# A change to a kernel

A Trainium2 kernel in Tile. Each change is traced through the code before it is run; then its result is given, and at the end why.

## The kernel

This version passes the check below.

~~~python
from contextlib import ExitStack
import concourse.bass as bass
import concourse.tile as tile
from concourse import mybir
from concourse._compat import with_exitstack
from concourse.masks import make_identity
F32 = mybir.dt.float32
I32 = mybir.dt.int32
AF = mybir.ActivationFunctionType
ALU = mybir.AluOpType
AX = mybir.AxisListType
P = 128
D = 256
NC_ = D // P
NH = 16
DH = D // NH
HB = P // DH
HID = 512
NM = HID // P
NE = 8
NG = 2
EPG = NE // NG
BB = 2
EPS = 1e-5
MASKED = -1.0e30
ALL_MASKED = -1.0e29
@with_exitstack
def kernel_body(
    ctx: ExitStack,
    tc: tile.TileContext,
    x: bass.AP,
    kv: bass.AP,
    kvT: bass.AP,
    mask: bass.AP,
    g_xattn: bass.AP,
    g_ffn: bass.AP,
    wT: bass.AP,
    b_o: bass.AP,
    w_inT: bass.AP,
    w1T: bass.AP,
    w_outT: bass.AP,
    w2T: bass.AP,
    wrT: bass.AP,
    b_r: bass.AP,
    out: bass.AP,
):
    nc = tc.nc
    NBLK, SK = kv.shape[0], kv.shape[1]
    TB = x.shape[0] // NBLK
    NT = TB // P
    QT = NT // BB
    VW = DH + 1
    NR = NG + NE
    cpool = ctx.enter_context(tc.tile_pool(name="const", bufs=1))
    p1 = ctx.enter_context(tc.tile_pool(name="p1", bufs=1))
    p2 = ctx.enter_context(tc.tile_pool(name="p2", bufs=2))
    p3 = ctx.enter_context(tc.tile_pool(name="p3", bufs=3))
    p4 = ctx.enter_context(tc.tile_pool(name="p4", bufs=4))
    ps_sc = ctx.enter_context(tc.tile_pool(name="ps_sc", bufs=1, space=bass.MemoryType.PSUM))
    ps_t = ctx.enter_context(tc.tile_pool(name="ps_t", bufs=2, space=bass.MemoryType.PSUM))
    ps_mm = ctx.enter_context(tc.tile_pool(name="ps_mm", bufs=4, space=bass.MemoryType.PSUM))
    x_v = x.rearrange("(n t p) d -> n p t d", p=P, t=NT)
    out_v = out.rearrange("(n p) d -> n p d", p=P)
    def load(i):
        s = {"i": i}
        s["x"] = p2.tile([P, NT, D], F32, tag="x", name=f"x_{i}")
        nc.sync.dma_start(s["x"], x_v[i])
        s["kT"] = p2.tile([P, BB, NC_, SK], F32, tag="kT", name=f"kT_{i}")
        nc.sync.dma_start(s["kT"], kvT[i])
        s["v"] = p2.tile([SK, BB, D], F32, tag="v", name=f"v_{i}")
        nc.sync.dma_start(s["v"], kv[i])
        s["mi"] = p2.tile([P, BB, SK], I32, tag="mi", name=f"mi_{i}")
        nc.sync.dma_start(s["mi"], mask[i].partition_broadcast(P))
        return s
    first = load(0)
    tgx = cpool.tile([P, 1], F32, tag="tgx", name="tgx")
    tgf = cpool.tile([P, 1], F32, tag="tgf", name="tgf")
    bo = cpool.tile([P, D], F32, tag="bo", name="bo")
    rb = cpool.tile([P, NR], F32, tag="rb", name="rb")
    wo_sb = cpool.tile([P, NC_, D], F32, tag="wo_sb", name="wo_sb")
    wr_sb = cpool.tile([P, NC_, NR], F32, tag="wr_sb", name="wr_sb")
    win_sb = cpool.tile([P, NC_, 2 * HID], F32, tag="win_sb", name="win_sb")
    w1_sb = cpool.tile([P, NC_, 2 * HID], F32, tag="w1_sb", name="w1_sb")
    wout_sb = cpool.tile([P, NM, D], F32, tag="wout_sb", name="wout_sb")
    w2_sb = cpool.tile([P, NM, NE * D], F32, tag="w2_sb", name="w2_sb")
    nc.scalar.dma_start(tgx, g_xattn.partition_broadcast(P))
    nc.scalar.dma_start(tgf, g_ffn.partition_broadcast(P))
    nc.scalar.dma_start(bo, b_o.partition_broadcast(P))
    nc.scalar.dma_start(rb, b_r.partition_broadcast(P))
    nc.scalar.dma_start(wo_sb, wT.rearrange("(c p) o -> p c o", p=P))
    nc.scalar.dma_start(wr_sb, wrT.rearrange("(c p) o -> p c o", p=P))
    nc.scalar.dma_start(win_sb, w_inT.rearrange("(c p) f -> p c f", p=P))
    nc.scalar.dma_start(w1_sb, w1T.rearrange("(c p) f -> p c f", p=P))
    nc.scalar.dma_start(wout_sb, w_outT.rearrange("(m p) o -> p m o", p=P))
    for m in range(NM):
        nc.scalar.dma_start(w2_sb[:, m, :], w2T[m * P : (m + 1) * P, :])
    ident = cpool.tile([P, P], F32, tag="ident", name="ident")
    make_identity(nc, ident)
    nhalf = cpool.tile([P, NT], F32, tag="nhalf", name="nhalf")
    nc.gpsimd.memset(nhalf, -0.5)
    hmask = cpool.tile([P, HB], F32, tag="hmask", name="hmask")
    nc.gpsimd.memset(hmask, 1.0)
    nc.gpsimd.affine_select(
        out=hmask, in_=hmask, compare_op=ALU.is_ge, fill=0.0,
        base=0, pattern=[[-DH, HB]], channel_multiplier=1,
    )
    nc.gpsimd.affine_select(
        out=hmask, in_=hmask, compare_op=ALU.is_ge, fill=0.0,
        base=DH - 1, pattern=[[DH, HB]], channel_multiplier=-1,
    )
    cmask = cpool.tile([P, QT, SK], F32, tag="cmask", name="cmask")
    nc.gpsimd.memset(cmask, 0.0)
    nc.gpsimd.affine_select(
        out=cmask, in_=cmask, compare_op=ALU.is_ge, fill=MASKED,
        base=0, pattern=[[P, QT], [-1, SK]], channel_multiplier=1,
    )
    low = cpool.tile([P, EPG, EPG], F32, tag="low", name="low")
    nc.gpsimd.memset(low, 1.0)
    nc.gpsimd.affine_select(
        out=low, in_=low, compare_op=ALU.is_gt, fill=0.0,
        base=0, pattern=[[1, EPG], [-1, EPG]], channel_multiplier=0,
    )
    nc.scalar.activation(tgx, tgx, AF.Tanh)
    nc.scalar.activation(tgf, tgf, AF.Tanh)
    nc.vector.tensor_scalar_mul(bo, bo, tgx)
    def stats(st, src, t):
        bn = p3.tile([P, 6], F32, tag="bn", name="bn")
        nc.vector.bn_stats(bn, src)
        nc.vector.bn_aggr(st[:, t, :], bn)
    def rstd_of(st, name):
        ve = p2.tile([P, NT], F32, tag="ve", name=f"ve_{name}")
        nc.vector.tensor_scalar_add(ve, st[:, :, 1], EPS)
        rs = p2.tile([P, NT], F32, tag="rs", name=f"rs_{name}")
        nc.gpsimd.tensor_tensor(rs, ve, nhalf, ALU.pow)
        return rs
    def norm_transpose(src, st, rs, dst, t):
        xn = p2.tile([P, D], F32, tag="xn", name="xn")
        nc.vector.tensor_scalar(
            xn, src, st[:, t, 0:1], rs[:, t : t + 1], ALU.subtract, ALU.mult
        )
        pt = ps_t.tile([P, 512], F32, tag="ps_t", name="pt")
        for c in range(NC_):
            nc.tensor.transpose(pt[:, c * P : (c + 1) * P], xn[:, c * P : (c + 1) * P], ident)
        nc.scalar.copy(
            dst[:, :, t * P : (t + 1) * P], pt[:, :D].rearrange("p (c q) -> p c q", c=NC_)
        )
    def pre(s):
        i = s["i"]
        s["kbd"] = []
        s["va"] = []
        for b in range(BB):
            kbd = p3.tile([P, NC_, HB, SK], F32, tag="kbd", name=f"kbd_{i}_{b}")
            for c in range(NC_):
                nc.gpsimd.tensor_tensor(
                    kbd[:, c],
                    s["kT"][:, b, c, :].unsqueeze(1).to_broadcast([P, HB, SK]),
                    hmask.unsqueeze(2).to_broadcast([P, HB, SK]),
                    ALU.mult,
                )
            s["kbd"].append(kbd)
            va = p4.tile([SK, NH, VW], F32, tag="va", name=f"va_{i}_{b}")
            nc.gpsimd.memset(va[:, :, DH:VW], 1.0)
            nc.gpsimd.tensor_copy(
                va[:, :, 0:DH], s["v"][:, b, :].rearrange("k (h d) -> k h d", d=DH)
            )
            s["va"].append(va)
        pad = p1.tile([P, BB, SK], F32, tag="pad", name=f"pad_{i}")
        nc.vector.tensor_scalar(pad, s["mi"], 1.0, MASKED, ALU.is_equal, ALU.mult)
        s["mb"] = p2.tile([P, BB, QT, SK], F32, tag="mb", name=f"mb_{i}")
        for b in range(BB):
            nc.vector.tensor_tensor(
                s["mb"][:, b], cmask, pad[:, b].unsqueeze(1).to_broadcast([P, QT, SK]), ALU.add
            )
        st = p2.tile([P, NT, 2], F32, tag="st", name=f"st_{i}")
        for t in range(NT):
            stats(st, s["x"][:, t, :], t)
        rs = rstd_of(st, f"a{i}")
        s["x1"] = p2.tile([P, NT, D], F32, tag="x1", name=f"x1_{i}")
        s["st2"] = p2.tile([P, NT, 2], F32, tag="st2", name=f"st2_{i}")
        s["qT"] = p1.tile([P, NC_, TB], F32, tag="qT", name=f"qT_{i}")
        for t in range(NT):
            yield
            norm_transpose(s["x"][:, t, :], st, rs, s["qT"], t)
        nc.gpsimd.tensor_tensor(
            s["x"], s["x"], bo.unsqueeze(1).to_broadcast([P, NT, D]), ALU.add
        )
        yield
    def scores(s, t, c):
        i, b, qt = s["i"], t // QT, t % QT
        HG = HB // 2
        sc = ps_sc.tile([P, 2, 512], F32, tag="sc", name=f"sc_{i}_{t}_{c}")
        for g in range(2):
            nc.tensor.matmul(
                sc[:, g, : HG * SK],
                lhsT=s["qT"][:, c, t * P : (t + 1) * P],
                rhs=s["kbd"][b][:, c, g * HG : (g + 1) * HG, :].rearrange("p h k -> p (h k)"),
                start=True,
                stop=True,
            )
        pr = p4.tile([P, HB, SK], F32, tag="pr", name=f"pr_{i}_{t}_{c}")
        nc.vector.tensor_tensor(
            pr.rearrange("p (g h) k -> p g h k", g=2),
            sc[:, :, : HG * SK].rearrange("p g (h k) -> p g h k", k=SK),
            s["mb"][:, b, qt, :].unsqueeze(1).unsqueeze(1).to_broadcast([P, 2, HG, SK]),
            ALU.add,
        )
        if c == 0:
            s["mx", t] = p3.tile([P, NC_, HB], F32, tag="mx", name=f"mx_{i}_{t}")
        mx = s["mx", t][:, c, :]
        nc.vector.tensor_reduce(mx, pr, AX.X, ALU.max)
        nc.vector.tensor_tensor(
            pr, pr, mx.unsqueeze(2).to_broadcast([P, HB, SK]), ALU.subtract
        )
        nc.scalar.activation(pr, pr, AF.Exp, scale=DH**-0.5)
        s["pr", t, c] = pr
    def transposed(s, t, c):
        i = s["i"]
        pr = s.pop(("pr", t, c))
        aT = p3.tile([SK, HB, P], F32, tag="aT", name=f"aT_{i}_{t}_{c}")
        HG = HB // 2
        for g in range(2):
            pt = ps_t.tile([P, 512], F32, tag="ps_t", name=f"ptr_{i}_{t}_{c}_{g}")
            for j in range(HG):
                nc.tensor.transpose(pt[:SK, j * P : (j + 1) * P], pr[:, g * HG + j, :], ident)
            dst = aT[:, g * HG : (g + 1) * HG, :].rearrange("k h q -> k (h q)")
            if g == 0:
                nc.scalar.copy(dst, pt[:SK, :])
            else:
                nc.vector.tensor_copy(dst, pt[:SK, :])
        s["aT", t, c] = aT
    def weighted(s, t):
        i, b = s["i"], t // QT
        av = ps_t.tile([P, 512], F32, tag="ps_t", name=f"av_{i}_{t}")
        for h in range(NH):
            nc.tensor.matmul(
                av[:, h * VW : (h + 1) * VW],
                lhsT=s["aT", t, h // HB][:, h % HB, :],
                rhs=s["va"][b][:, h, :],
                start=True,
                stop=True,
            )
        avv = av[:, : NH * VW].rearrange("p (h v) -> p h v", v=VW)
        mx = s["mx", t].rearrange("p c h -> p (c h)")
        rc = p3.tile([P, NH], F32, tag="rc", name=f"rc_{i}_{t}")
        nc.vector.scalar_tensor_tensor(rc, mx, ALL_MASKED, avv[:, :, DH], ALU.is_gt, ALU.mult)
        nc.vector.reciprocal(rc, rc)
        nc.vector.scalar_tensor_tensor(rc, mx, ALL_MASKED, rc, ALU.is_gt, ALU.mult)
        o = p2.tile([P, NH, DH], F32, tag="o", name=f"o_{i}_{t}")
        nc.vector.tensor_tensor(
            o, avv[:, :, 0:DH], rc.unsqueeze(2).to_broadcast([P, NH, DH]), ALU.mult
        )
        s["o", t] = o
    def o_transposed(s, t):
        i = s["i"]
        of = s.pop(("o", t)).rearrange("p h d -> p (h d)")
        pt = ps_t.tile([P, 512], F32, tag="ps_t", name=f"pot_{i}_{t}")
        for c in range(NC_):
            nc.tensor.transpose(pt[:, c * P : (c + 1) * P], of[:, c * P : (c + 1) * P], ident)
        oT = p2.tile([P, D], F32, tag="oT", name=f"oT_{i}_{t}")
        nc.scalar.copy(oT, pt[:, :D])
        s["oT", t] = oT
    def o_proj(s, t):
        i = s["i"]
        oT = s.pop(("oT", t))
        po = ps_t.tile([P, 512], F32, tag="ps_t", name=f"po_{i}_{t}")
        for c in range(NC_):
            nc.tensor.matmul(
                po[:, :D],
                lhsT=oT[:, c * P : (c + 1) * P],
                rhs=wo_sb[:, c, :],
                start=(c == 0),
                stop=(c == NC_ - 1),
            )
        x1 = s["x1"][:, t, :]
        nc.vector.scalar_tensor_tensor(
            x1, po[:, :D], tgx, s["x"][:, t, :], ALU.mult, ALU.add
        )
        stats(s["st2"], x1, t)
    def attend(s):
        for t in range(NT + 1):
            if t < NT:
                scores(s, t, 0)
                yield
            if t > 0:
                weighted(s, t - 1)
                yield
            if t < NT:
                scores(s, t, 1)
                yield
            if t > 0:
                o_transposed(s, t - 1)
                yield
            if t < NT:
                transposed(s, t, 0)
                yield
            if t > 0:
                o_proj(s, t - 1)
                yield
            if t < NT:
                transposed(s, t, 1)
                yield
    def route(s):
        i = s["i"]
        rs = rstd_of(s["st2"], f"f{i}")
        s["xT"] = p1.tile([P, NC_, TB], F32, tag="xT", name=f"xT_{i}")
        for t in range(NT):
            norm_transpose(s["x1"][:, t, :], s["st2"], rs, s["xT"], t)
            yield
        pl = ps_t.tile([P, 512], F32, tag="ps_t", name=f"pl_{i}")
        for t in range(NT):
            for c in range(NC_):
                nc.tensor.matmul(
                    pl[:, t * NR : (t + 1) * NR],
                    lhsT=s["xT"][:, c, t * P : (t + 1) * P],
                    rhs=wr_sb[:, c, :],
                    start=(c == 0),
                    stop=(c == NC_ - 1),
                )
        def small(tag, *shape):
            return p2.tile([P, NT, *shape], F32, tag=tag, name=f"{tag}_{i}")
        V = nc.vector
        lg = small("lg", NR)
        V.tensor_tensor(
            lg,
            pl[:, : NT * NR].rearrange("p (t r) -> p t r", r=NR),
            rb.unsqueeze(1).to_broadcast([P, NT, NR]),
            ALU.add,
        )
        gm = small("gm", 1)
        V.tensor_tensor(gm, lg[:, :, 0:1], lg[:, :, 1:2], ALU.max)
        ge = small("ge", NG)
        V.tensor_tensor(ge, lg[:, :, 0:NG], gm.to_broadcast([P, NT, NG]), ALU.subtract)
        nc.scalar.activation(ge, ge, AF.Exp)
        gs = small("gs", 1)
        V.tensor_tensor(gs, ge[:, :, 0:1], ge[:, :, 1:2], ALU.add)
        sel = small("sel", NG)
        V.tensor_tensor(sel[:, :, 0:1], lg[:, :, 0:1], lg[:, :, 1:2], ALU.is_ge)
        V.tensor_tensor(sel[:, :, 1:2], lg[:, :, 1:2], lg[:, :, 0:1], ALU.is_gt)
        el = small("el", EPG)
        eh = small("eh", EPG)
        V.tensor_tensor(
            el, lg[:, :, NG : NG + EPG], sel[:, :, 0:1].to_broadcast([P, NT, EPG]), ALU.mult
        )
        V.tensor_tensor(
            eh, lg[:, :, NG + EPG : NR], sel[:, :, 1:2].to_broadcast([P, NT, EPG]), ALU.mult
        )
        V.tensor_tensor(el, el, eh, ALU.add)
        em = small("em", 1)
        V.tensor_reduce(em, el, AX.X, ALU.max)
        ex = small("ex", EPG)
        V.tensor_tensor(ex, el, em.to_broadcast([P, NT, EPG]), ALU.subtract)
        nc.scalar.activation(ex, ex, AF.Exp)
        es = small("es", 1)
        V.tensor_reduce(es, ex, AX.X, ALU.add)
        q4 = [P, NT, EPG, EPG]
        ek = el.unsqueeze(2).to_broadcast(q4)
        ej = el.unsqueeze(3).to_broadcast(q4)
        gt = small("gt", EPG, EPG)
        eq = small("eq", EPG, EPG)
        V.tensor_tensor(gt, ek, ej, ALU.is_gt)
        V.tensor_tensor(eq, ek, ej, ALU.is_equal)
        V.tensor_tensor(eq, eq, low.unsqueeze(1).to_broadcast(q4), ALU.mult)
        V.tensor_tensor(gt, gt, eq, ALU.add)
        ahead = small("ahead", EPG)
        V.tensor_reduce(ahead, gt, AX.X, ALU.add)
        V.scalar_tensor_tensor(ex, ahead, 1.5, ex, ALU.is_lt, ALU.mult)
        V.tensor_tensor(es, es, gs, ALU.mult)
        V.reciprocal(es, es)
        V.tensor_scalar_mul(es, es, tgf)
        V.tensor_tensor(ex, ex, es.to_broadcast([P, NT, EPG]), ALU.mult)
        s["w"] = small("w", NG, EPG)
        for g in range(NG):
            V.tensor_tensor(
                s["w"][:, :, g, :],
                ex,
                sel[:, :, g : g + 1].to_broadcast([P, NT, EPG]),
                ALU.mult,
            )
        yield
    def attention(s):
        yield from attend(s)
        yield from route(s)
    def hidden(s):
        i = s["i"]
        s["g"] = p1.tile([P, NM, TB], F32, tag="gT", name=f"gT_{i}")
        s["h"] = p1.tile([P, NM, TB], F32, tag="hT", name=f"hT_{i}")
        for w, dst in ((win_sb, s["g"]), (w1_sb, s["h"])):
            for m in range(NM):
                ab = []
                for half in range(2):
                    ph = ps_mm.tile([P, 512], F32, tag="ps_mm", name=f"ph_{i}_{m}_{half}")
                    f0 = half * HID + m * P
                    for c in range(NC_):
                        nc.tensor.matmul(
                            ph[:, :TB],
                            lhsT=w[:, c, f0 : f0 + P],
                            rhs=s["xT"][:, c, :],
                            start=(c == 0),
                            stop=(c == NC_ - 1),
                        )
                    ab.append(ph)
                sa = p2.tile([P, TB], F32, tag="sa", name=f"sa_{i}_{m}")
                nc.scalar.activation(sa, ab[0][:, :TB], AF.Silu)
                nc.vector.tensor_tensor(dst[:, m, :], sa, ab[1][:, :TB], ALU.mult)
                yield
    def experts(s):
        i = s["i"]
        for t in range(NT):
            acc = p2.tile([P, D], F32, tag="acc", name=f"acc_{i}_{t}")
            py = ps_mm.tile([P, 512], F32, tag="ps_mm", name=f"pys_{i}_{t}")
            for m in range(NM):
                nc.tensor.matmul(
                    py[:, :D],
                    lhsT=s["g"][:, m, t * P : (t + 1) * P],
                    rhs=wout_sb[:, m, :],
                    start=(m == 0),
                    stop=(m == NM - 1),
                )
            nc.vector.scalar_tensor_tensor(
                acc, py[:, :D], tgf, s["x1"][:, t, :], ALU.mult, ALU.add
            )
            yield
            for e in range(0, NE, 2):
                py = ps_mm.tile([P, 512], F32, tag="ps_mm", name=f"py_{i}_{t}_{e}")
                for m in range(NM):
                    nc.tensor.matmul(
                        py,
                        lhsT=s["h"][:, m, t * P : (t + 1) * P],
                        rhs=w2_sb[:, m, e * D : (e + 2) * D],
                        start=(m == 0),
                        stop=(m == NM - 1),
                    )
                for k in range(2):
                    g, j = divmod(e + k, EPG)
                    nc.vector.scalar_tensor_tensor(
                        acc,
                        py[:, k * D : (k + 1) * D],
                        s["w"][:, t, g, j : j + 1],
                        acc,
                        ALU.mult,
                        ALU.add,
                    )
                if e + 2 == NE:
                    nc.sync.dma_start(out_v[i * NT + t], acc)
                yield
    def run(main, n_main, side, n_side):
        done = 0
        for k, _ in enumerate(main):
            while side is not None and done * n_main < (k + 1) * n_side:
                if next(side, "end") == "end":
                    side = None
                done += 1
        for _ in side or ():
            pass
    n_pre, n_att, n_exp, n_hid = NT + 1, 7 * NT + NT + 1, NT * (1 + NE // 2), 2 * NM
    cur = first
    for _ in pre(cur):
        pass
    for _ in attention(cur):
        pass
    for i in range(NBLK):
        nxt = load(i + 1) if i + 1 < NBLK else None
        run(hidden(cur), n_hid, pre(nxt) if nxt else None, n_pre + 1)
        run(experts(cur), n_exp, attention(nxt) if nxt else None, n_att + 4)
        cur = nxt
def kernel(
    x, ctx_1024, mask_BxS2_if0, g_xattn, g_ffn, L0_xattn_W, L0_xattn_b, L0_ffn_w_in,
    L0_ffn_w_out, L0_ffn_w1, L0_ffn_w2, L0_ffn_wg, L0_ffn_we, L0_ffn_gb, L0_ffn_eb,
):
    import numpy as np
    import concourse.bacc as bacc
    from concourse.bass_utils import run_bass_kernel_spmd
    x, ctx = np.asarray(x), np.asarray(ctx_1024)
    w2 = np.asarray(L0_ffn_w2)
    B, SQ, _ = x.shape
    SK = ctx.shape[1]
    NBLK = B // BB
    grouped = ctx.reshape(NBLK, BB, SK, D)
    ins = {
        "x": x.reshape(B * SQ, D),
        "kv": grouped.transpose(0, 2, 1, 3),
        "kvT": grouped.reshape(NBLK, BB, SK, NC_, P).transpose(0, 4, 1, 3, 2),
        "mask": np.asarray(mask_BxS2_if0).reshape(NBLK, BB, SK),
        "g_xattn": np.asarray(g_xattn),
        "g_ffn": np.asarray(g_ffn),
        "wT": np.asarray(L0_xattn_W).T,
        "b_o": np.asarray(L0_xattn_b),
        "w_inT": np.asarray(L0_ffn_w_in).T,
        "w1T": np.asarray(L0_ffn_w1).T,
        "w_outT": np.asarray(L0_ffn_w_out).T,
        "w2T": w2.transpose(2, 0, 1).reshape(w2.shape[2], -1),
        "wrT": np.concatenate([np.asarray(L0_ffn_wg), np.asarray(L0_ffn_we)]).T,
        "b_r": np.concatenate([np.asarray(L0_ffn_gb), np.asarray(L0_ffn_eb)]),
    }
    nc = bacc.Bacc("TRN2", target_bir_lowering=False, num_devices=1)
    arrays, args = {}, []
    for name, a in ins.items():
        a = np.ascontiguousarray(a)
        arrays[f"in_{name}"] = a
        args.append(
            nc.dram_tensor(f"in_{name}", a.shape, mybir.dt.from_np(a.dtype), kind="ExternalInput").ap()
        )
    res = nc.dram_tensor("out_0", (B * SQ, D), F32, kind="ExternalOutput").ap()
    with tile.TileContext(nc) as tc:
        kernel_body(tc, *args, res)
    r = run_bass_kernel_spmd(nc, [arrays], core_ids=[0])
    return r.results[0]["out_0"].reshape(B, SQ, D)
~~~

## The check

Each version is built for the chip and then run in the instruction-level simulator with its race detector on. The run must end, and the outputs must be finite and agree with the reference within bounds. A version can fail by a data race, a semaphore race, a deadlock, NaN or inf, wrong values, a read of memory that it has not written, or a refusal by the build. The simulator fills memory that was never written with NaN and refuses most reads of bytes that still belong to an earlier tile. Tile gives a tile its slot at its first write; tiles of one tag take their slots in the order in which the code first writes them, while other ready work may be reordered; a deadlock over slots is found when the kernel is built.

## Change 1, to the kernel above

~~~diff
--- before.py
+++ after.py
@@ -20,6 +20,10 @@
 NE = 8
 NG = 2
 EPG = NE // NG
+PAIRS = [(a, b) for a in range(EPG) for b in range(a + 1, EPG)]
+NP = len(PAIRS)
+NB = NG * NP
+REC = HID + D + 4
 BB = 2
 EPS = 1e-5
 MASKED = -1.0e30
@@ -42,6 +46,7 @@
     w2T: bass.AP,
     wrT: bass.AP,
     b_r: bass.AP,
+    bk: bass.AP,
     out: bass.AP,
 ):
     nc = tc.nc
@@ -51,6 +56,8 @@
     QT = NT // BB
     VW = DH + 1
     NR = NG + NE
+    NTOK = x.shape[0]
+    LAG = NB * (P - 1) // P
     cpool = ctx.enter_context(tc.tile_pool(name="const", bufs=1))
     p1 = ctx.enter_context(tc.tile_pool(name="p1", bufs=1))
     p2 = ctx.enter_context(tc.tile_pool(name="p2", bufs=2))
@@ -59,8 +66,8 @@
     ps_sc = ctx.enter_context(tc.tile_pool(name="ps_sc", bufs=1, space=bass.MemoryType.PSUM))
     ps_t = ctx.enter_context(tc.tile_pool(name="ps_t", bufs=2, space=bass.MemoryType.PSUM))
     ps_mm = ctx.enter_context(tc.tile_pool(name="ps_mm", bufs=4, space=bass.MemoryType.PSUM))
+    rows = tc.dram_tile([NB // 2 * NTOK, REC], F32, name="rows")
     x_v = x.rearrange("(n t p) d -> n p t d", p=P, t=NT)
-    out_v = out.rearrange("(n p) d -> n p d", p=P)
     def load(i):
         s = {"i": i}
         s["x"] = p2.tile([P, NT, D], F32, tag="x", name=f"x_{i}")
@@ -94,6 +101,37 @@
     nc.scalar.dma_start(wout_sb, w_outT.rearrange("(m p) o -> p m o", p=P))
     for m in range(NM):
         nc.scalar.dma_start(w2_sb[:, m, :], w2T[m * P : (m + 1) * P, :])
+    bks = cpool.tile([P, 6, NB], F32, tag="bks", name="bks")
+    nc.scalar.dma_start(bks, bk.partition_broadcast(P))
+    above = cpool.tile([P, P], F32, tag="above", name="above")
+    nc.gpsimd.memset(above, 1.0)
+    nc.gpsimd.affine_select(
+        out=above, in_=above, compare_op=ALU.is_gt, fill=0.0,
+        base=0, pattern=[[1, P]], channel_multiplier=-1,
+    )
+    ones = cpool.tile([P, P], F32, tag="ones", name="ones")
+    nc.gpsimd.memset(ones, 1.0)
+    tok = cpool.tile([P, NTOK // P], I32, tag="tok", name="tok")
+    nc.gpsimd.iota(tok, pattern=[[P, NTOK // P]], base=0, channel_multiplier=1)
+    prow = cpool.tile([P, 1], F32, tag="prow", name="prow")
+    nc.gpsimd.iota(
+        prow, pattern=[[1, 1]], base=0, channel_multiplier=1, allow_small_or_imprecise_dtypes=True
+    )
+    MAXS = LAG + NT + NB - 1
+    slot = cpool.tile([P, MAXS], F32, tag="slot", name="slot")
+    nc.gpsimd.iota(
+        slot, pattern=[[1, MAXS]], base=0, channel_multiplier=0, allow_small_or_imprecise_dtypes=True
+    )
+    unit = cpool.tile([P, NB], F32, tag="unit", name="unit")
+    nc.gpsimd.memset(unit, 1.0)
+    cnt0 = p2.tile([P, NB], F32, tag="cnt", name="cnt_init")
+    nc.gpsimd.memset(cnt0, 0.0)
+    done0 = p2.tile([P, NB], F32, tag="done", name="done_init")
+    nc.gpsimd.memset(done0, 0.0)
+    none = cpool.tile([P, REC], F32, tag="none", name="none")
+    nc.gpsimd.memset(none, 0.0)
+    nc.sync.dma_start(rows[0:P, :], none)
+    state = {"cnt": cnt0, "done": done0, "items": []}
     ident = cpool.tile([P, P], F32, tag="ident", name="ident")
     make_identity(nc, ident)
     nhalf = cpool.tile([P, NT], F32, tag="nhalf", name="nhalf")
@@ -326,6 +364,7 @@
             rb.unsqueeze(1).to_broadcast([P, NT, NR]),
             ALU.add,
         )
+        V.tensor_scalar_max(lg, lg, -3.0e38)
         gm = small("gm", 1)
         V.tensor_tensor(gm, lg[:, :, 0:1], lg[:, :, 1:2], ALU.max)
         ge = small("ge", NG)
@@ -363,50 +402,189 @@
         V.tensor_tensor(gt, gt, eq, ALU.add)
         ahead = small("ahead", EPG)
         V.tensor_reduce(ahead, gt, AX.X, ALU.add)
-        V.scalar_tensor_tensor(ex, ahead, 1.5, ex, ALU.is_lt, ALU.mult)
+        top = small("top", EPG)
+        V.tensor_single_scalar(top, ahead, 1.5, ALU.is_lt)
         V.tensor_tensor(es, es, gs, ALU.mult)
         V.reciprocal(es, es)
         V.tensor_scalar_mul(es, es, tgf)
         V.tensor_tensor(ex, ex, es.to_broadcast([P, NT, EPG]), ALU.mult)
-        s["w"] = small("w", NG, EPG)
+        pr6 = small("pr6", NP)
+        wt = small("wt", 2, NP)
+        k = 0
+        for a in range(EPG - 1):
+            n = EPG - 1 - a
+            sh = [P, NT, n]
+            V.tensor_tensor(
+                pr6[:, :, k : k + n],
+                top[:, :, a : a + 1].to_broadcast(sh), top[:, :, a + 1 : EPG], ALU.mult,
+            )
+            V.tensor_tensor(
+                wt[:, :, 0, k : k + n],
+                pr6[:, :, k : k + n], ex[:, :, a : a + 1].to_broadcast(sh), ALU.mult,
+            )
+            V.tensor_tensor(
+                wt[:, :, 1, k : k + n], pr6[:, :, k : k + n], ex[:, :, a + 1 : EPG], ALU.mult
+            )
+            k += n
+        s["wab"] = small("wab", 2)
+        V.tensor_reduce(s["wab"], wt, AX.X, ALU.add)
+        oh = small("oh", NB)
         for g in range(NG):
             V.tensor_tensor(
-                s["w"][:, :, g, :],
-                ex,
-                sel[:, :, g : g + 1].to_broadcast([P, NT, EPG]),
-                ALU.mult,
-            )
+                oh[:, :, g * NP : (g + 1) * NP],
+                pr6, sel[:, :, g : g + 1].to_broadcast([P, NT, NP]), ALU.mult,
+            )
+        pk = ps_t.tile([P, 512], F32, tag="ps_t", name=f"pk_{i}")
+        ohf = oh.rearrange("p t b -> p (t b)")
+        nc.tensor.matmul(pk[:, : NT * NB], lhsT=above, rhs=ohf, start=True, stop=True)
+        nc.tensor.matmul(pk[:, 128 : 128 + NT * NB], lhsT=ones, rhs=ohf, start=True, stop=True)
         yield
+        rank = pk[:, : NT * NB].rearrange("p (t b) -> p t b", b=NB)
+        tot = pk[:, 128 : 128 + NT * NB].rearrange("p (t b) -> p t b", b=NB)
+        pos = small("pos", NB)
+        for t in range(NT):
+            V.tensor_tensor(pos[:, t, :], rank[:, t, :], state["cnt"], ALU.add)
+            cnt = p2.tile([P, NB], F32, tag="cnt", name=f"cnt_{i}_{t}")
+            V.tensor_tensor(cnt, state["cnt"], tot[:, t, :], ALU.add)
+            state["cnt"] = cnt
+        s["cnt"] = state["cnt"]
+        V.tensor_tensor(pos, pos, bks[:, 3:4, :].to_broadcast([P, NT, NB]), ALU.mult)
+        V.tensor_tensor(pos, pos, bks[:, 0:1, :].to_broadcast([P, NT, NB]), ALU.add)
+        V.tensor_tensor(pos, pos, oh, ALU.mult)
+        posf = small("posf", 1)
+        V.tensor_reduce(posf, pos, AX.X, ALU.add)
+        s["pos"] = p2.tile([P, NT, 1], I32, tag="posi", name=f"posi_{i}")
+        V.tensor_copy(s["pos"], posf)
+        yield
+    def listing(name, n, total, last):
+        V = nc.vector
+        def small(tag, *shape, dt=F32):
+            pool = p2 if tag == "item" else p1
+            return pool.tile([P, *shape], dt, tag=f"{tag}{n}", name=f"{tag}_{name}")
+        ci = small("ci", NB, dt=I32)
+        if last:
+            V.tensor_scalar_add(ci, total, float(P - 1))
+        else:
+            V.tensor_copy(ci, total)
+        V.tensor_single_scalar(ci, ci, P.bit_length() - 1, ALU.arith_shift_right)
+        av = small("av", NB)
+        V.tensor_copy(av, ci)
+        V.tensor_tensor(av, av, state["done"], ALU.subtract)
+        cum = small("cum", NB)
+        V.tensor_tensor_scan(cum, unit, av, 0.0, ALU.mult, ALU.add)
+        before = small("before", NB)
+        V.tensor_tensor(before, cum, av, ALU.subtract)
+        sh = [P, n, NB]
+        sl = slot[:, :n].unsqueeze(2).to_broadcast(sh)
+        mine = small("mine", n, NB)
+        other = small("other", n, NB)
+        V.tensor_tensor(mine, cum.unsqueeze(1).to_broadcast(sh), sl, ALU.is_gt)
+        V.tensor_tensor(other, before.unsqueeze(1).to_broadcast(sh), sl, ALU.is_gt)
+        V.tensor_tensor(mine, mine, other, ALU.subtract)
+        skip = small("skip", NB)
+        V.tensor_tensor(skip, state["done"], before, ALU.subtract)
+        V.tensor_scalar_mul(skip, skip, float(P))
+        at = small("at", n, NB)
+        V.scalar_tensor_tensor(
+            at, sl, float(P), skip.unsqueeze(1).to_broadcast(sh), ALU.mult, ALU.add
+        )
+        got = small("got", n, 6)
+        def take(j, values):
+            V.tensor_tensor(other, mine, values, ALU.mult)
+            V.tensor_reduce(got[:, :, j : j + 1], other, AX.X, ALU.add)
+        if last:
+            V.tensor_tensor(other, total.unsqueeze(1).to_broadcast(sh), at, ALU.subtract)
+            take(3, other)
+            take(4, bks[:, 3:4, :].to_broadcast(sh))
+            take(5, bks[:, 5:6, :].to_broadcast(sh))
+        V.tensor_tensor(at, at, bks[:, 3:4, :].to_broadcast(sh), ALU.mult)
+        V.tensor_tensor(
+            at, at, bks[:, 4:5, :].to_broadcast(sh), ALU.add
+        )
+        take(0, at)
+        take(1, bks[:, 1:2, :].to_broadcast(sh))
+        take(2, bks[:, 2:3, :].to_broadcast(sh))
+        item = small("item", n, 3, dt=I32)
+        V.tensor_copy(item, got[:, :, 0:3])
+        live = None
+        if last:
+            live = small("live", n)
+            V.scalar_tensor_tensor(live, got[:, :, 4], prow, got[:, :, 5], ALU.mult, ALU.add)
+            V.tensor_tensor(live, live, got[:, :, 3], ALU.is_lt)
+            end = small("end", NB)
+            V.tensor_copy(end, ci)
+            V.tensor_scalar_mul(end, end, float(P))
+            to = small("to", NB)
+            V.tensor_scalar_add(to, total, prow)
+            V.tensor_tensor(end, to, end, ALU.is_ge)
+            V.tensor_tensor(to, to, bks[:, 3, :], ALU.mult)
+            V.tensor_tensor(to, to, bks[:, 0, :], ALU.add)
+            V.scalar_tensor_tensor(to, end, float(NB * NTOK), to, ALU.mult, ALU.add)
+            toi = small("toi", NB, dt=I32)
+            V.tensor_copy(toi, to)
+            for b in range(NB):
+                nc.gpsimd.indirect_dma_start(
+                    out=rows,
+                    out_offset=bass.IndirectOffsetOnAxis(ap=toi[:, b : b + 1], axis=0),
+                    in_=none,
+                    in_offset=None,
+                    bounds_check=NB // 2 * NTOK - 1,
+                    oob_is_err=False,
+                )
+        if not last:
+            add = small("add", NB)
+            V.tensor_reduce(add, mine.rearrange("p s b -> p b s"), AX.X, ALU.add)
+            done = p2.tile([P, NB], F32, tag="done", name=f"done_{name}")
+            V.tensor_tensor(done, state["done"], add, ALU.add)
+            state["done"] = done
+        return [(f"{name}_{k}", item, k, live) for k in range(n)]
     def attention(s):
         yield from attend(s)
         yield from route(s)
-    def hidden(s):
+    def dense(s):
         i = s["i"]
         s["g"] = p1.tile([P, NM, TB], F32, tag="gT", name=f"gT_{i}")
-        s["h"] = p1.tile([P, NM, TB], F32, tag="hT", name=f"hT_{i}")
-        for w, dst in ((win_sb, s["g"]), (w1_sb, s["h"])):
-            for m in range(NM):
-                ab = []
-                for half in range(2):
-                    ph = ps_mm.tile([P, 512], F32, tag="ps_mm", name=f"ph_{i}_{m}_{half}")
-                    f0 = half * HID + m * P
-                    for c in range(NC_):
-                        nc.tensor.matmul(
-                            ph[:, :TB],
-                            lhsT=w[:, c, f0 : f0 + P],
-                            rhs=s["xT"][:, c, :],
-                            start=(c == 0),
-                            stop=(c == NC_ - 1),
-                        )
-                    ab.append(ph)
-                sa = p2.tile([P, TB], F32, tag="sa", name=f"sa_{i}_{m}")
-                nc.scalar.activation(sa, ab[0][:, :TB], AF.Silu)
-                nc.vector.tensor_tensor(dst[:, m, :], sa, ab[1][:, :TB], ALU.mult)
-                yield
-    def experts(s):
-        i = s["i"]
+        for m in range(NM):
+            ab = []
+            for half in range(2):
+                ph = ps_mm.tile([P, 512], F32, tag="ps_mm", name=f"ph_{i}_{m}_{half}")
+                f0 = half * HID + m * P
+                for c in range(NC_):
+                    nc.tensor.matmul(
+                        ph[:, :TB],
+                        lhsT=win_sb[:, c, f0 : f0 + P],
+                        rhs=s["xT"][:, c, :],
+                        start=(c == 0),
+                        stop=(c == NC_ - 1),
+                    )
+                ab.append(ph)
+            sa = p2.tile([P, TB], F32, tag="sa", name=f"sa_{i}_{m}")
+            nc.scalar.activation(sa, ab[0][:, :TB], AF.Silu)
+            nc.vector.tensor_tensor(s["g"][:, m, :], sa, ab[1][:, :TB], ALU.mult)
+            yield
         for t in range(NT):
-            acc = p2.tile([P, D], F32, tag="acc", name=f"acc_{i}_{t}")
+            ab = []
+            for half in range(2):
+                ph = ps_mm.tile([P, HID], F32, tag="ps_mm", name=f"pr_{i}_{t}_{half}")
+                for c in range(NC_):
+                    nc.tensor.matmul(
+                        ph,
+                        lhsT=s["xT"][:, c, t * P : (t + 1) * P],
+                        rhs=w1_sb[:, c, half * HID : (half + 1) * HID],
+                        start=(c == 0),
+                        stop=(c == NC_ - 1),
+                    )
+                ab.append(ph)
+            sa = p2.tile([P, HID], F32, tag="sa", name=f"sr_{i}_{t}")
+            nc.scalar.activation(sa, ab[0], AF.Silu)
+            rec = p3.tile([P, REC], F32, tag="rec", name=f"rec_{i}_{t}")
+            nc.gpsimd.tensor_copy(rec[:, HID + D : HID + D + 2], s["wab"][:, t, :])
+            nc.gpsimd.tensor_copy(
+                rec[:, HID + D + 2 : HID + D + 3].bitcast(I32), tok[:, i * NT + t : i * NT + t + 1]
+            )
+            nc.gpsimd.memset(rec[:, HID + D + 3 : REC], 0.0)
+            nc.vector.tensor_tensor(rec[:, 0:HID], sa, ab[1], ALU.mult)
+            yield
             py = ps_mm.tile([P, 512], F32, tag="ps_mm", name=f"pys_{i}_{t}")
             for m in range(NM):
                 nc.tensor.matmul(
@@ -417,32 +595,74 @@
                     stop=(m == NM - 1),
                 )
             nc.vector.scalar_tensor_tensor(
-                acc, py[:, :D], tgf, s["x1"][:, t, :], ALU.mult, ALU.add
+                rec[:, HID : HID + D], py[:, :D], tgf, s["x1"][:, t, :], ALU.mult, ALU.add
+            )
+            nc.gpsimd.indirect_dma_start(
+                out=rows,
+                out_offset=bass.IndirectOffsetOnAxis(ap=s["pos"][:, t, :], axis=0),
+                in_=rec,
+                in_offset=None,
             )
             yield
-            for e in range(0, NE, 2):
-                py = ps_mm.tile([P, 512], F32, tag="ps_mm", name=f"py_{i}_{t}_{e}")
-                for m in range(NM):
-                    nc.tensor.matmul(
-                        py,
-                        lhsT=s["h"][:, m, t * P : (t + 1) * P],
-                        rhs=w2_sb[:, m, e * D : (e + 2) * D],
-                        start=(m == 0),
-                        stop=(m == NM - 1),
-                    )
-                for k in range(2):
-                    g, j = divmod(e + k, EPG)
-                    nc.vector.scalar_tensor_tensor(
-                        acc,
-                        py[:, k * D : (k + 1) * D],
-                        s["w"][:, t, g, j : j + 1],
-                        acc,
-                        ALU.mult,
-                        ALU.add,
-                    )
-                if e + 2 == NE:
-                    nc.sync.dma_start(out_v[i * NT + t], acc)
+    def pair_tile(one):
+        name, item, k, live = one
+        r = p3.tile([P, REC], F32, tag="r", name=f"r_{name}")
+        first = nc.sync.value_load(item[0:1, k, 0:1], min_val=0, max_val=NB // 2 * NTOK - P)
+        nc.sync.dma_start(r, rows[bass.ds(first, P), :])
+        e_at = [
+            nc.tensor.value_load(item[0:1, k, 1 + j : 2 + j], min_val=0, max_val=(NE - 1) * D)
+            for j in range(2)
+        ]
+        ids = r[:, HID + D + 2 : HID + D + 3].bitcast(I32)
+        if live is not None:
+            idf = p3.tile([P, 1], F32, tag="idf", name=f"idf_{name}")
+            nc.vector.scalar_tensor_tensor(
+                idf, ids, -float(NTOK), live[:, k : k + 1], ALU.add, ALU.mult
+            )
+            ids = p3.tile([P, 1], I32, tag="ids", name=f"ids_{name}")
+            nc.vector.tensor_scalar_add(ids, idf, float(NTOK))
+        pt = ps_mm.tile([P, 512], F32, tag="ps_mm", name=f"hp_{name}")
+        for m in range(NM):
+            nc.tensor.transpose(pt[:, m * P : (m + 1) * P], r[:, m * P : (m + 1) * P], ident)
+        hT = p2.tile([P, NM, P], F32, tag="hT", name=f"hT_{name}")
+        nc.scalar.copy(hT.rearrange("p m q -> p (m q)"), pt)
+        yield
+        py = ps_mm.tile([P, 512], F32, tag="ps_mm", name=f"py_{name}")
+        for j in range(2):
+            for m in range(NM):
+                nc.tensor.matmul(
+                    py[:, j * D : (j + 1) * D],
+                    lhsT=hT[:, m, :],
+                    rhs=w2_sb[:, m, bass.ds(e_at[j], D)],
+                    start=(m == 0),
+                    stop=(m == NM - 1),
+                )
+            if j == 0:
                 yield
+        acc = p3.tile([P, D], F32, tag="acc", name=f"acc_{name}")
+        src = r[:, HID : HID + D]
+        for j in range(2):
+            nc.vector.scalar_tensor_tensor(
+                acc,
+                py[:, j * D : (j + 1) * D],
+                r[:, HID + D + j : HID + D + j + 1],
+                src,
+                ALU.mult,
+                ALU.add,
+            )
+            src = acc
+        nc.gpsimd.indirect_dma_start(
+            out=out,
+            out_offset=bass.IndirectOffsetOnAxis(ap=ids, axis=0),
+            in_=acc,
+            in_offset=None,
+            bounds_check=NTOK - 1,
+            oob_is_err=False,
+        )
+        yield
+    def chain(*parts):
+        for p in parts:
+            yield from p
     def run(main, n_main, side, n_side):
         done = 0
         for k, _ in enumerate(main):
@@ -452,17 +672,31 @@
                 done += 1
         for _ in side or ():
             pass
-    n_pre, n_att, n_exp, n_hid = NT + 1, 7 * NT + NT + 1, NT * (1 + NE // 2), 2 * NM
+    n_pre, n_att = NT + 1, 7 * NT + 1 + NT + 3
     cur = first
     for _ in pre(cur):
         pass
     for _ in attention(cur):
         pass
+    queue, n_done = [], 0
     for i in range(NBLK):
         nxt = load(i + 1) if i + 1 < NBLK else None
-        run(hidden(cur), n_hid, pre(nxt) if nxt else None, n_pre + 1)
-        run(experts(cur), n_exp, attention(nxt) if nxt else None, n_att + 4)
+        main = chain(dense(cur), *(pair_tile(k) for k in queue))
+        run(
+            main, 3 * NT + 3 * len(queue),
+            chain(pre(nxt), attention(nxt)) if nxt else None, n_pre + n_att,
+        )
+        queue, n = [], NT * (i + 1) - LAG - n_done
+        if nxt and n > 0:
+            queue = listing(f"q{i}", n, cur["cnt"], False)
+            n_done += n
+        if i + 2 == NBLK:
+            rest = listing("last", NBLK * NT + NB - 1 - n_done, nxt["cnt"], True)
         cur = nxt
+    with tc.manual_schedule(engines={mybir.EngineType.PE, mybir.EngineType.SP}):
+        for one in rest:
+            for _ in pair_tile(one):
+                pass
 def kernel(
     x, ctx_1024, mask_BxS2_if0, g_xattn, g_ffn, L0_xattn_W, L0_xattn_b, L0_ffn_w_in,
     L0_ffn_w_out, L0_ffn_w1, L0_ffn_w2, L0_ffn_wg, L0_ffn_we, L0_ffn_gb, L0_ffn_eb,
@@ -491,6 +725,17 @@
         "w2T": w2.transpose(2, 0, 1).reshape(w2.shape[2], -1),
         "wrT": np.concatenate([np.asarray(L0_ffn_wg), np.asarray(L0_ffn_we)]).T,
         "b_r": np.concatenate([np.asarray(L0_ffn_gb), np.asarray(L0_ffn_eb)]),
+        "bk": np.array(
+            [
+                [b // 2 * B * SQ + b % 2 * (B * SQ - 1) for b in range(NB)],
+                [(g * EPG + a) * D for g in range(NG) for a, _ in PAIRS],
+                [(g * EPG + b) * D for g in range(NG) for _, b in PAIRS],
+                [1 - b % 2 * 2 for b in range(NB)],
+                [b // 2 * B * SQ + b % 2 * (B * SQ - P) for b in range(NB)],
+                [b % 2 * (P - 1) for b in range(NB)],
+            ],
+            np.float32,
+        ),
     }
     nc = bacc.Bacc("TRN2", target_bir_lowering=False, num_devices=1)
     arrays, args = {}, []
~~~

### Trace

1. Hunks in order.
 - Constants: `PAIRS` has 6 entries, `NP`=6, `NB`=12, `REC`=512+256+4=772. The new argument `bk` is a [6,12] table.
 - `LAG`=12*127//128=11. A new DRAM tile `rows` is [6*NTOK, 772]. `out_v` goes.
 - New constants: `bks`, `above`, `ones`, `tok`, `prow`, `slot`, `unit`, `none`, and initial `cnt`/`done` in p2 (bufs=2). `rows[0:P]` is zeroed.
 - `route`: clamp of `lg`, `top`, pair weights `wab`, one-hot `oh`, prefix counts in `pk` (ps_t), running `cnt`, integer `pos`.
 - `listing`: turns counts into tile starts and expert columns. The last call also zeroes padding rows.
 - `hidden`/`experts` become `dense` (record scatter) and `pair_tile` (row load, two expert products, scatter to `out`).
 - Driver: one `run` per block, queues, and `rest` under `manual_schedule`. The host builds `bk`.

2. Do the prefix counts give unique rows? `above` keeps `q - p > 0`, so `lhsT=above` gives out[q] = the sum over p<q: the strict rank. `ones` gives the column total on every partition. `pk` holds columns 0:NT*NB and 128:128+NT*NB. With TB at most one bank, NT is at most 4, so these are 0:48 and 128:176, inside 2 KiB. The second `start=True` clears bits of the same bank, but the first product is a single finished matmul and its data stays; the Trainium skill's PSUM page says bits, not data, are cleared. Each `V.tensor_tensor` reading `rank` or `tot` has one PSUM input and one SBUF input. Unique ranks follow.

3. Is `oh` exactly one-hot? `sel` uses is_ge and is_gt, so one group is picked. `ahead` with the `low` tie-break ranks the four experts, and `top` marks exactly two. The loop a=0,1,2 fills k=0:3, 3:5, 5:6 of `pr6`, in `PAIRS` order (01,02,03,12,13,23). `wt` row 0 takes `ex[a]`, row 1 `ex[b]`, matching `bk` rows 1 and 2. All NP entries are written before the reduction to `wab`. The scale `es` still carries `tgf`.

4. Row addressing. Even bins use start b//2*NTOK and direction +1; odd bins use end NTOK-1 and direction -1. For bin 1, rank 0 goes to NTOK-1. Tile 0 starts at NTOK-128 by `bk` row 4, so partition p holds rank 127-p. `live` computes -1*p+127 < total - 128*idx, which agrees. Two facing bins hold at most NTOK records together, so records never meet. Could padding of one reach the other's records? Only if the gap between them is under a padding, which needs nearly all tokens in two of twelve bins; the printed lines do not exclude it, but it is remote for drawn inputs. Values remain integers far below 2^24, so fp32 arithmetic and the I32 copy are exact.

5. Listing counts. After block i, the sum of floor(c/128) is at least NT*(i+1) - 12*127/128, hence at least NT*(i+1)-11, equal to `LAG`. So `n = NT*(i+1) - LAG - n_done` asks only for full tiles. With NT=4 the first listing is i=2, n=1; i=3 gives n=4. Finally the ceilings sum to at most NBLK*NT+11 = `NBLK * NT + NB - 1`. With n_done=NT*(NBLK-1)-11, last n = NT+22 = 26 = `MAXS`. `slot[:, :n]` stays inside.
 `cum` is a running sum through `tensor_tensor_scan` with `unit`; `mine` is cum>slot minus before>slot, one bin per slot. `at` = 128*(slot - before + done), the bin's next local tile. `take(3, other)` multiplies in place, elementwise, and reduces before the next `take`. Correct.

6. Are rows always written before a read? Queued tiles are full, and `dense(cur)` for all blocks up to i is emitted before `listing(f"q{i}")` feeds the next run. For the last tiles, `to`=total+p is kept below `end`=128*ci and otherwise shifted by 12*NTOK beyond `bounds_check`; both directions stay out of range (odd: 12*NTOK minus at most about NTOK plus base). Padding rows thus get zeros from `none`. Dead slots have `mine`=0, start 0, experts 0; rows 0:128 were zeroed at the start. Their `live` is 0<0, false, so id = NTOK, dropped by `bounds_check=NTOK - 1`. Padding ids likewise. No NaN path appears: `rec` columns 0:512, 512:768, 768:770, 770 and 771 are all written.

7. Do the `rows` accesses have an order? Scatters name the whole tile `rows`, loads name `rows[bass.ds(first, P)]`. Tile derives the waits from tile accesses, so scatter, zeroing and load are ordered conservatively. The Trainium skill's DMA page says two DMAs on an engine are not ordered without the completion wait; that wait is Tile's here. Indices are unique inside each live scatter, as that page demands. Scatters to `out` hit each token once.

8. Slot deadlock over `cnt` (bufs=2)? `listing(f"q{i}", n, cur["cnt"], False)` reads cnt_i_3 after `attention(nxt)` has emitted four newer `cnt` tiles. cnt_{i+1}_0 takes the slot of cnt_i_2; cnt_{i+1}_1 needs the slot of cnt_i_3, which is released only after that listing. Does the listing need cnt_{i+1}? It uses `cnt_i_3`, `done` of the previous listing, constants and its own tags; `done` and `item` rotate through two slots whose former readers are earlier runs. It is ready work on other tags, so it may pass the stalled write. `pk` is held meanwhile, but the listing takes no PSUM. No cycle. Only `listing("last", ...)` reads `nxt["cnt"]`, and no cnt follows it.

9. Other tags. `xT` is bufs=1 and route(nxt) may be emitted before dense(cur) has emitted its last `xT` reads. The nxt write stalls holding `ps_t`; `dense` uses `ps_mm`, `sa`, `rec`, `gT`, none of which waits on `ps_t`. Its scatter uses cur `pos`, bufs=2, already computed. It closes. `ps_mm` has four slots: a dense pair plus `pys`, or `hp` then `py`, in one chain. PSUM totals 2+2+4=8 banks. In the tail, PE and SP run each pair tile in code order, and `r`, `acc`, `hT` are each freed after their last access.

10. Operand legality. GpSimd touches only SBUF and DRAM. `rec[...].bitcast(I32)` is a 4-byte column at an aligned offset. `py` columns 0:256 then 256:512 are finished groups in turn, so the second `start` harms no open sum; each DVE accumulation has one PSUM input. `w2_sb[:, m, bass.ds(e_at[j], D)]` has maximum 7*256, ending at 2048. `value_load` on `nc.sync` and `nc.tensor` reads `item`, written on all partitions. `tc.dram_tile` and `manual_schedule` are not printed.

11. Space. Growth is mainly `rec` and `r` (3088 B times 3 each), `none`, the listing tiles (about 7 KB) and `acc` at bufs=3, against the old 8 KiB `hT` becoming 2 KiB times 2. SK is not printed and scales `kbd` and `pr`, so the total cannot be formed. A key length of 64 leaves ample room; 128 would be tight or over. This stays the main residue.

12. Weighing. No certain fault was met. The riskiest new access is the displaced `cur["cnt"]` read, closed by the listing depending on nothing from nxt; next is the read of padding rows, closed by the `none` scatter and `live`. Remaining doubt lies in SBUF size and unprinted builder calls. The forecast is a pass.

Verdict before the run: it passes the check (chance of passing: 69 in 100).

### Result

The version passed the check.

## Why change 1 passed

A near version produced NaN or inf:

~~~text
NonfiniteError: rows_81 has 28564 nan elements, 28.90625%
~~~

From that version to this one (the hunks that bear on the fault; 6 others are left out):

~~~diff
--- before.py
+++ after.py
@@ -129,4 +129,7 @@
     done0 = p2.tile([P, NB], F32, tag="done", name="done_init")
     nc.gpsimd.memset(done0, 0.0)
+    none = cpool.tile([P, REC], F32, tag="none", name="none")
+    nc.gpsimd.memset(none, 0.0)
+    nc.sync.dma_start(rows[0:P, :], none)
     state = {"cnt": cnt0, "done": done0, "items": []}
     ident = cpool.tile([P, P], F32, tag="ident", name="ident")
@@ -502,4 +507,29 @@
         item = small("item", n, 3, dt=I32)
         V.tensor_copy(item, got[:, :, 0:3])
+        live = None
+        if last:
+            live = small("live", n)
+            V.scalar_tensor_tensor(live, got[:, :, 4], prow, got[:, :, 5], ALU.mult, ALU.add)
+            V.tensor_tensor(live, live, got[:, :, 3], ALU.is_lt)
+            end = small("end", NB)
+            V.tensor_copy(end, ci)
+            V.tensor_scalar_mul(end, end, float(P))
+            to = small("to", NB)
+            V.tensor_scalar_add(to, total, prow)
+            V.tensor_tensor(end, to, end, ALU.is_ge)
+            V.tensor_tensor(to, to, bks[:, 3, :], ALU.mult)
+            V.tensor_tensor(to, to, bks[:, 0, :], ALU.add)
+            V.scalar_tensor_tensor(to, end, float(NB * NTOK), to, ALU.mult, ALU.add)
+            toi = small("toi", NB, dt=I32)
+            V.tensor_copy(toi, to)
+            for b in range(NB):
+                nc.gpsimd.indirect_dma_start(
+                    out=rows,
+                    out_offset=bass.IndirectOffsetOnAxis(ap=toi[:, b : b + 1], axis=0),
+                    in_=none,
+                    in_offset=None,
+                    bounds_check=NB // 2 * NTOK - 1,
+                    oob_is_err=False,
+                )
         if not last:
             add = small("add", NB)
~~~

The easiest place to break is a partly filled last tile. `pair_tile` always loads 128 rows through `rows[bass.ds(first, P), :]`, but `dense` writes only one row per token, so the end of a bin's last tile has no record behind it.

The near version's message fits this: 28564 / 772 = 37, and 37 / 128 = 28.90625%. Exactly 37 whole rows of one 128-row load had never been written, and the simulator fills such memory with NaN.

Two additions cover both kinds of unwritten row:
- In the `last` listing, `to` starts at `total` plus `prow`. Rows below `128*ci` get zeros from `none`; the rest are pushed beyond `bounds_check` by `float(NB * NTOK)`.
- A slot with no bin has start 0, and `nc.sync.dma_start(rows[0:P, :], none)` writes rows 0 to 127 first.

The message does not name the slot. Each line alone was not run.

`live` sends the ids of those rows to `NTOK`, which `bounds_check=NTOK - 1` drops, so zero records reach no output. Queued tiles need no padding: `ci` is a floor there and `n` asks only for full tiles.

The deciding rule, that the simulator fills memory never written with NaN, comes from the stated check and the message.

On a chip. No chip run of this version is shown, and a pass in the simulator leaves that open.

The trace in hindsight. The forecast was right. Step 6 decided it: it followed padding rows to the `none` scatter, dead slots to the zeroed `rows[0:P]`, and both to ids of `NTOK`. Step 5 supports it: 12 - 11 = 1, then 16 - 11 - 1 = 4, then `NT` + 22 = 26 = `MAXS`.

Step 4's overlap of padding with a facing bin was left as remote, and the pass on drawn inputs does not exclude it for skewed routing; not run. Steps 7 and 10 rested on the unprinted `tc.dram_tile` and `manual_schedule`, and step 11 on the unprinted SK. The pass settles the build and space doubts for this check, and the `cnt` slot question of step 8.

To carry over. When a kernel scatters records into DRAM bins and then loads fixed 128-row tiles, find who writes each row past a bin's count and each row an empty slot points to, before the load. Dropping their ids at the output does not make the rows written.
